# A change to a kernel

A Trainium2 kernel in Tile. Each change is traced through the code before it is run; then its result is given, and at the end why.

## The inputs

From the reference program:

~~~python
kernel_name = 'mk_flamingo_gated_d4_seqx_r8_5b54b5'
~~~

The reference program's inputs, by name, type and shape:

~~~text
x: float32 [32, 128, 128]
ctx_2048: float32 [32, 128, 256]
itok_Bx1_68_817: int32 [32, 1]
mask_BxS2_ik0: int32 [32, 128]
mask_BxS2_if0: int32 [32, 128]
g_xattn: float32 [4]
g_ffn: float32 [4]
L0_xattn_b: float32 [128]
L0_ffn_w1_w: float32 [512, 128]
L0_ffn_w1_s: float32 [512]
L0_ffn_w2_w: float32 [512, 128]
L0_ffn_w2_s: float32 [512]
L0_ffn_h1_w: float32 [512, 512]
L0_ffn_h1_s: float32 [512]
L0_ffn_h2_w: float32 [512, 512]
L0_ffn_h2_s: float32 [512]
L0_ffn_w3_w: float32 [128, 512]
L0_ffn_w3_s: float32 [128]
L1_xattn_w_qkv: float32 [384, 128]
L1_xattn_w_proj: float32 [128, 128]
L1_xattn_b_proj: float32 [128]
L1_ffn_g1: float32 [128]
L1_ffn_g2: float32 [128]
L1_ffn_w_down: float32 [128, 64]
L1_ffn_wq: float32 [64, 64]
L1_ffn_wk: float32 [64, 64]
L1_ffn_wv: float32 [64, 64]
L1_ffn_w_up: float32 [64, 128]
L1_ffn_router_w: float32 [128, 8]
L1_ffn_w1: float32 [8, 128, 256]
L1_ffn_w2: float32 [8, 256, 128]
L1_ffn_w3: float32 [8, 128, 256]
L2_xattn_b: float32 [1]
L2_ffn_gamma: float32 [128]
L2_ffn_beta: float32 [128]
L2_ffn_Wg: float32 [8, 128]
L2_ffn_bg: float32 [8]
L2_ffn_W1: float32 [8, 512, 128]
L2_ffn_b1: float32 [8, 512]
L2_ffn_W2: float32 [8, 128, 512]
L2_ffn_b2: float32 [8, 128]
L3_xattn_W_in: float32 [128, 128]
L3_xattn_b_in: float32 [128]
L3_xattn_g_res: float32 [128]
L3_xattn_g_init: float32 [256]
L3_ffn_w_gate: float32 [512, 128]
L3_ffn_w_up: float32 [512, 128]
L3_ffn_w_down: float32 [128, 512]
~~~

## The kernel

This version passes the check below. Parts that the changes do not touch are left out, as marked.

~~~python
import math
from contextlib import ExitStack
from itertools import chain
import ml_dtypes
import numpy as np
import concourse.bass as bass
import concourse.tile as tile
from concourse import mybir
from concourse._compat import with_exitstack
F32 = mybir.dt.float32
F32R = mybir.dt.float32r
BF = mybir.dt.bfloat16
# ... lines 13 to 16 left out
PSUM = bass.MemoryType.PSUM
DRAM = bass.MemoryType.DRAM
P = 128
NB = 4
E = 8
D = 128
EPS = 1e-5
LOTS = dict(r1=(0, 8, 512), r2=(0, 8, 512))
MAGIC = 12582912.0
class _Cols:
    def __init__(self, **widths):
        self.at, self.n = {}, 0
        for name, w in widths.items():
            self.at[name] = (self.n, w)
            self.n += w
    def __call__(self, t, name, parts=slice(None)):
        a, w = self.at[name]
        return t[parts, a : a + w]
CST = _Cols(
    ident=128, cosq=128, sinq=128, cosk=128, sink=128, iota_s=128, decay=128, tri=128, ones=128,
    iota_p=1, rev=8, **{n: 8 for n in LOTS},
)
CBF = _Cols(ident=128, ones=128, causal=128, tri=128)
COL = _Cols(
    s1=4, s2=4, h1s=4, h2s=4, w3s=1, g1=1, g2=1, gamma=1, beta=1, g_res=1, b=1,
)
ROW = _Cols(g_init=128, b_proj=128, b_in=128, bg=8, gates=8, b=1)
W0 = _Cols(w1=512, w2=512, h1=2048, h2=2048, w3=512)
# ... lines 45 to 49 left out
    first, end, slots = LOTS[lot]
    cap = (end - first) * NB * P
    more = (2 * cap - E) // slots
    return cap, more, E * cap // slots + more + 1
@with_exitstack
def tile_flamingo_gated(
    ctx: ExitStack,
    tc: tile.TileContext,
    x: bass.AP,
    ctx_kT: bass.AP,
    ctx_all: bass.AP,
    seq_len: bass.AP,
    mask: bass.AP,
    patch_lens: bass.AP,
    cst_d: bass.AP,
    cbf_d: bass.AP,
    col_d: bass.AP,
    row_d: bass.AP,
    w0_d: bass.AP,
    wa_d: bass.AP,
    e1_d: bass.AP,
    e2_d: bass.AP,
    w3_d: bass.AP,
    wg_d: bass.AP,
    out: bass.AP,
):
    nc = tc.nc
# ... lines 77 to 113 stand in the diff
    ones_b = CBF(cbf, "ones")
    iota_p = CST(cst, "iota_p")
# ... lines 116 to 133 stand in the diff
        nc.vector.tensor_copy(mid, scratch)
# ... lines 135 to 147 stand in the diff
            flat(out), lhsT=ones_b[0:3, :], rhs=three[:, None, a - at : a - at + w].to_broadcast([3, NB, w]),
# ... lines 149 to 166 stand in the diff
        nc.gpsimd.tensor_tensor(r, r, m05.to_broadcast([P, NB]), ALU.pow)
        return r
    def moments(pool, *parts):
        n = len(parts)
        st = pool.tile([P, NB, n, 6], F32, tag="bst", name="bst")
        mv = pool.tile([P, NB, 2], F32, tag="bmv", name="bmv", bufs=3)
        for b in range(NB):
            for i, a in enumerate(parts):
                nc.vector.bn_stats(out=st[:, b, i], in_=a[:, b, :])
        for b in range(NB):
            nc.vector.bn_aggr(out=mv[:, b], in_=st[:, b].rearrange("p i s -> p (i s)"))
        return mv
    def bc(a, n=D):
        return a[:, :, None].to_broadcast([a.shape[0], a.shape[1], n])
    def rms_scale(pool, *parts):
        mv = moments(pool, *parts)
        ms = pool.tile([P, NB], F32, tag="st", name="ms")
        nc.vector.tensor_tensor(ms, mv[:, :, 0], mv[:, :, 0], ALU.mult)
        nc.vector.tensor_tensor(ms, ms, mv[:, :, 1], ALU.add)
        return rsqrt(pool, ms)
    def scaled(out, a, mv, r, halves=False):
        for b in range(NB):
            to, of = out[:, b, :], a[:, b, :]
            if halves:
                to = to.rearrange("p (e h d) -> p e h d", e=2, d=8)
                of = of.rearrange("p (h e d) -> p e h d", e=2, d=8)
            nc.vector.tensor_scalar(to, of, mv[:, b, 0:1], r[:, b : b + 1], ALU.subtract, ALU.mult)
    def layernorm(pool, a, tag="y", bufs=None, halves=False, again=None, behind=None):
        mv = moments(pool, a)
        if again:
            w = pool.tile([P, 2, NB], F32, tag="w2", name="w2")
            nc.vector.tensor_scalar(w[:, 0], mv[:, :, 1], EPS, None, ALU.add)
            nc.vector.tensor_scalar(w[:, 1], mv[:, :, 1], 1.0 + EPS, EPS * EPS, ALU.mult, ALU.add)
            w2 = w.rearrange("p i b -> p (i b)")
            nc.gpsimd.tensor_tensor(w2, w2, m05.to_broadcast([P, 2 * NB]), ALU.pow)
# ... lines 202 to 207 left out
        if tag:
            y = pool.tile([P, NB, D], F32, tag=tag, name="y", bufs=bufs)
# ... lines 210 to 212 left out
        h = pool.tile([P, NB, D], F32, tag=again, name="h")
        scaled(h, a, mv, r2)
        return y, h
    def transposed(psum, a, n=D, bufs=None):
        tp = psum.tile([P, NB, P], F32, tag="tp", name="tp", bufs=bufs)
        for b in range(NB):
            nc.tensor.transpose(tp[:n, b, :], a[:, b, :], ident)
        return tp[:n]
    def flat(a):
        return a.rearrange("p b s -> p (b s)")
    def add_gated(xg, i, res):
        nc.vector.scalar_tensor_tensor(flat(xg), flat(res), gates[:, i : i + 1], flat(xg), ALU.mult, ALU.add)
    def augmented(pool, src, H, dv, tag, engine):
        va = pool.tile([P, NB, H, dv + 1], F32, tag=tag, name=tag, bufs=3)
        engine(va[:, :, :, 0:dv], src.rearrange("p b (h d) -> p b h d", h=H))
        nc.gpsimd.memset(va[:, :, :, dv : dv + 1], 1.0)
        return va
    def parts_of(pool, src, H, name, query, scale=None):
        n = src.shape[0]
        d = n // H
        hml = pool.tile([P, 3, NB * P], BF, tag="hml", name="hml")[:n]
        whole = pool.tile([P, NB * P], F32, tag="whole", name="whole", bufs=1)[:n]
        rest = pool.tile([P, NB * P], F32, tag="rest", name="rest", bufs=1)[:n]
        if scale is None:
            nc.scalar.copy(whole, src)
        else:
            nc.scalar.mul(whole, src, scale)
        nc.gpsimd.tensor_copy(hml[:, 0], whole)
        nc.vector.tensor_tensor(rest, whole, hml[:, 0], ALU.subtract)
        nc.gpsimd.tensor_copy(hml[:, 1], rest)
        nc.vector.tensor_tensor(hml[:, 2], rest, hml[:, 1], ALU.subtract)
        if query:
            t = dram.tile([d, 3, H, NB * P], BF, name=name)
            for c in range(3):
                nc.sync.dma_start(out=t[:, c].rearrange("d h n -> h d n"), in_=hml[:, c])
        else:
            t = dram.tile([H, d, 3, 3 * NB * P], BF, name=name)
            nc.sync.dma_start(
                out=t.rearrange("h d a n -> (h d) a n"),
                in_=hml.rearrange("p c n -> p (c n)")[:, None, :].to_broadcast([n, 3, 3 * NB * P]),
# ... lines 253 to 268 stand in the diff
        def take(self):
            i = self.at % len(self.tiles)
            self.at += 1
            for rows, value in self.readied.pop(i, []):
                nc.gpsimd.memset(self.tiles[i].rearrange("p m b k -> p (m b k)")[rows], value)
            return self.tiles[i]
    class Stacks:
        def __init__(self, H, d, queries, keys, bias=None, readied=()):
            self.bias, self.slots, self.readied = bias, [queries] + keys, readied
            self.H, self.halves = H, max(1, d // 8)
            self.d = d // self.halves
            self.ahead = {}
        def load(self, n, parts, at, group):
            t = self.slots[n].take()
            heads = slice(0, 9 * self.d)
            for e in range(self.halves):
                dst = t[heads, 4 * e : 4 * (e + 1)]
                if n == 0:
                    first = (self.H * e + 4 * at) * NB * P
                    src = parts.rearrange("d c h n -> (d c) (h n)")[:, first : first + 4 * NB * P]
                    nc.sync.dma_start(
                        out=dst.rearrange("p m b k -> p (m b k)"),
                        in_=src[:, None, :].to_broadcast([3 * self.d, 3, 4 * NB * P]),
                    )
                else:
                    src = parts.rearrange("(h e) d a (c n) -> e (d a c) h n", e=self.halves, n=NB * P)[e]
                    nc.sync.dma_start(
                        out=dst.rearrange("p m b k -> p m (b k)"), in_=src[:, 4 * at : 4 * (at + 1)]
                    )
            if n and self.bias:
                rows = bias_rows[self.bias][:, group * NB * P : (group + 1) * NB * P]
                nc.sync.dma_start(
                    out=t[72:75, 0:4].rearrange("p m b k -> p m (b k)"),
                    in_=rows[:, None, :].to_broadcast([3, 4, NB * P]),
                )
            return t
        def loads(self, group, q, keys, at):
            for slots, rows, value in self.readied:
                slots.ready(rows, value)
            self.readied = ()
            return self.load(0, q, at, group), [self.load(i + 1, k, at, group) for i, k in enumerate(keys)]
# ... lines 310 to 314 left out
    class Pipe:
        AHEAD = 4
        def __init__(self):
            self.todo, self.last, self.afters, self.place, self.fill = [], None, [], [[]], []
            self.fills = [(self.fill, 1)]
            self.owed = [0, 0]
        def run(self, parts, before, after):
            for weights, products in parts:
                self.todo.append([weights, products, None])
# ... lines 324 to 326 left out
            for _ in before:
                pass
        @staticmethod
        def advance(queue):
            if queue:
                try:
                    next(queue[0])
                except StopIteration:
                    queue.pop(0)
# ... lines 336 to 341 left out
        def turn(self, ahead):
            self.place.append(to_place[:])
            to_place.clear()
            place = self.place.pop(0)
# ... lines 346 to 348 left out
            to_finish.clear()
            if len(self.todo) > ahead:
                self.todo[0][0]()
            if self.last:
                _, products, after = self.last
                products()
                if after:
                    self.afters.append(after())
            self.last = self.todo.pop(0) if len(self.todo) > ahead else None
# ... lines 358 to 362 left out
        def flush(self):
# ... lines 364 to 367 left out
            to_finish.clear()
# ... lines 369 to 377 left out
    def attention(banks, r, g, q, keys, values, o, following=None, causal=False):
        pool, psum, avs, n_weights = banks
        n_keys = len(keys)
        n_units = r.H // 4
        dv = values[0].shape[-1] - 1
        loaded = r.ahead
# ... lines 384 to 388 left out
        def product(dst, stat, mov, b, start, whole):
            n = r.halves
            for h in range(4):
                for e in range(n):
                    rows = slice(0, P if whole and e == n - 1 else 96)
# ... lines 394 to 397 left out
        def unit(u):
            state = {}
            def maxima(bp):
# ... lines 401 to 430 left out
                if bp == 1:
# ... lines 432 to 434 left out
                    rest = pool.tile([P, 16], F32, tag="mrest", name="mrest")
                    split3(negp[:, 0], negp[:, 1], negp[:, 2], whole, rest)
                    to_place.append(lambda: placed(negp, dq))
            def placed(negp, dq):
                tp = psum.tile([48, P], BF, tag="tp", name="tpn")
                nc.tensor.transpose(tp, negp.rearrange("p c x -> p (c x)"), ident_b)
                rows = pool.tile([48, P], BF, tag="mrows", name="mrows")
# ... lines 442 to 478 left out
            def normalized(ot):
                tp = psum.tile([P, NB, 4, 32], F32, tag="tp", name="tpo")
# ... lines 481 to 494 left out
    class Routes:
        def __init__(self, keep, name):
            self.name = name
            self.begin, end, self.slots = LOTS[name]
            self.cap, self.more, self.blocks = _room(name)
            self.slot = keep.tile([P, end - self.begin, 2, NB], I32, name=f"slot_{name}")
            self.weight = keep.tile([P, end - self.begin, 2, NB], F32, name=f"weight_{name}")
            self.done = False
            self.total = keep.tile([P, E], BF, name=f"total_{name}")
            nc.vector.memset(self.total, 0.0)
            self.room = dram.tile([self.blocks, P, self.slots // P * D], F32, name=f"by_expert_{name}")
            n = 2048 // self.slots
            clear.extend(self.room[i : min(i + n, self.blocks)] for i in range(0, self.blocks, n))
        def rows(self):
# ... lines 509 to 513 left out
        def store(self, rows, slots):
            ins = nc.gpsimd.indirect_dma_start(
# ... lines 516 to 519 left out
        def take(self, pool, psum, g, logits, rows, gate, eps):
# ... lines 521 to 555 left out
            pos = psum.tile([P, NB, E], F32, tag="tp", name="pos")
            nc.tensor.matmul(flat(pos), lhsT=CBF(cbf, "tri"), rhs=flat(mine), start=True, stop=False)
            nc.tensor.matmul(flat(pos), lhsT=ones_b, rhs=flat(before), start=False, stop=True)
            at = t("t_at")
# ... lines 560 to 577 left out
        def tables(self, pool, psum):
            n = self.more
            cnt = psum.tile([E, 1], F32, tag="tp", name="cnt")
# ... lines 581 to 586 left out
            pe = psum.tile([1, 2, E], F32, tag="tp", name="pe")
# ... lines 588 to 595 left out
            row = pool.tile([1, 3, n], F32, tag="row", name="row", bufs=1)
# ... lines 597 to 606 left out
        def run(self, pool, psum, weights, cols, turned, hidden, n_f, finish, spare=1):
# ... lines 608 to 620 left out
            def load(i):
                block, e = static(i) if i < E else dynamic(i - E)
                w = pool.tile([P, cols.n], F32, tag="w", name="w", bufs=3)
                nc.sync.dma_start(out=w, in_=weights[e].rearrange("o p n -> (o p) n"))
                xt = pool.tile([P, n_c, D], F32, tag="xt", name="xt", bufs=2 + spare)
                ins = nc.sync.dma_start(
                    out=xt.rearrange("p c d -> p (c d)"), in_=self.room[block].rearrange("o p n -> (o p) n")
                )
                self.apart(ins, "tiles", "no two tiles share a block")
                return block, w, xt
            def turn(a):
                tp = psum.tile([P, n_c, P], F32, tag="tp", name="tpe")
                for c in range(n_c):
                    nc.tensor.transpose(tp[:, c, :], a[:, c, :], ident)
                return tp
            def first(i):
                block, w, xt = loaded.pop(i)
                xT = pool.tile([P, self.slots], F32, tag="xT", name="xT")
                turned(xT, flat(turn(xt)))
                return block, w, hidden(w, xT)
            def second(block, w, hid):
                y = psum.tile([P, self.slots], F32, tag="y", name="ye")
                w2 = cols(w, "w2").rearrange("p (f d) -> p f d", d=D)
# ... lines 644 to 648 left out
            def third(block, yT):
                yt = pool.tile([P, n_c, D], F32, tag="yt", name="yt")
                nc.vector.tensor_copy(yt, turn(yT))
                ins = nc.sync.dma_start(out=self.room[block].rearrange("o p n -> (o p) n"), in_=flat(yt))
                self.apart(ins, "tiles", "no two tiles share a block")
            n = E + self.more
            loaded = {0: load(0), 1: load(1)}
            yield
            hid, done = first(0), None
            table = self.tables(pool, psum)
            yield
            for i in range(n):
                if i + 2 < n:
                    loaded[i + 2] = load(i + 2)
# ... lines 663 to 667 left out
                yield
            third(*done)
            self.done = True
        def fetch(self, pool, g, bufs=2):
            g -= self.begin
            got = pool.tile([P, 2, NB, D], F32, tag="got", name="got", bufs=bufs)
            def one(b, k):
                ins = nc.gpsimd.indirect_dma_start(
                    out=got[:, k, b, :], out_offset=None, in_=self.rows(),
                    in_offset=bass.IndirectOffsetOnAxis(ap=self.slot[:, g, k, b : b + 1], axis=0),
                )
                tc.keep_in_program_order(ins)
            to_fetch.extend(lambda b=b, k=k: one(b, k) for b in range(NB) for k in range(2))
            return got
        def add(self, g, got):
            for b in range(NB):
                for k in range(2):
                    nc.vector.scalar_tensor_tensor(
                        xs[g][:, b, :], got[:, k, b, :], self.weight[:, g - self.begin, k, b : b + 1], xs[g][:, b, :],
                        ALU.mult, ALU.add,
                    )
    class Layer:
        def __init__(self, stacks, before, given, after, causal=False):
            self.stacks, self.before, self.given, self.after, self.causal = stacks, before, given, after, causal
        def begin(self, g):
            q, keys, _, _ = self.given(g)
            self.stacks.ahead[0] = self.stacks.loads(g, q, keys, 0)
    def attend(pipe, banks, jobs):
# ... lines 696 to 699 left out
        for _ in layer.before(g):
            pass
        for i, (layer, g) in enumerate(jobs):
# ... lines 703 to 705 left out
            parts = attention(
                banks, layer.stacks, g, *layer.given(g), (lambda: then.begin(n)) if then else None, layer.causal
            )
            pipe.run(parts, then.before(n) if then else iter(()), lambda layer=layer, g=g: layer.after(g))
        pipe.drain()
    def shared(pool):
        class psum:
            @staticmethod
            def tile(shape, dtype, tag=None, name=None, bufs=None):
                return pool.tile(shape, dtype, tag="h", name=name)
        return psum
    def attention_pools(stack, name, bufs, n_weights):
        pool = stack.enter_context(tc.tile_pool(name=name, bufs=2))
        stack.enter_context(nc.allow_low_precision(reason="exact parts"))
        psum = stack.enter_context(tc.tile_pool(name=f"{name}_ps", bufs=bufs, space=PSUM))
        avs = []
        for i in range(bufs):
            av = psum.tile([P, 512], F32, name=f"av{i}", bufs=1)
            nc.vector.memset(av, 0.0)
            avs.append(av)
        return pool, psum, avs, n_weights
    def mlp_pools(stack, name):
        pool = stack.enter_context(tc.tile_pool(name=name, bufs=2))
        psum = stack.enter_context(tc.tile_pool(name=f"{name}_ps", bufs=2, space=PSUM))
        return pool, psum
    def values_of(pool, g):
        v = pool.tile([P, NB, D], F32, tag="v", name="v", bufs=1)
        nc.sync.dma_start(out=v, in_=ctx_all[g * NB : (g + 1) * NB, :, D:].rearrange("b s d -> s b d"))
        return v
    ctx_keys = []
# ... lines 736 to 742 stand in the diff
        psum_h = stack.enter_context(tc.tile_pool(name="f0_ps", bufs=2, space=PSUM))
# ... lines 744 to 750 stand in the diff
            h1 = W0(w0, "h1").rearrange("p (c o) -> p c o", c=4)
            h2 = W0(w0, "h2").rearrange("p (c o) -> p c o", c=4)
            w3 = W0(w0, "w3").rearrange("p (c o) -> p c o", c=4)
            zeros = mlp.tile([P, 512], F32, name="zeros")
            nc.gpsimd.memset(zeros, 0.0)
# ... lines 756 to 773 stand in the diff
                xT = mlp.tile([P, NB * P], F32, tag="xT", name="xT")
                nc.vector.tensor_copy(xT, flat(transposed(psum, y)))
                h = mlp.tile([P, 4, 512], F32, tag="h", name="h", bufs=2)
                for f in range(4):
                    fs = slice(f * P, (f + 1) * P)
                    p1 = psum_h.tile([P, 512], F32, tag="h", name="p1")
                    nc.tensor.matmul(p1, lhsT=W0(w0, "w1")[:, fs], rhs=xT, start=True, stop=True)
                    p2 = psum_h.tile([P, 512], F32, tag="h", name="p2")
                    nc.tensor.matmul(p2, lhsT=W0(w0, "w2")[:, fs], rhs=xT, start=True, stop=True)
                    sil = mlp.tile([P, 512], F32, tag="sil", name="sil", bufs=2)
                    nc.scalar.activation(sil, p1, AF.Silu, scale=COL(col, "s1")[:, f : f + 1])
                    nc.vector.scalar_tensor_tensor(
                        h[:, f, :], p2, COL(col, "s2")[:, f : f + 1], sil, ALU.mult, ALU.mult
                    )
                    if f % 2:
                        cleared()
                        yield
                for wt, sc in ((h1, "h1s"), (h2, "h2s")):
                    hn = mlp.tile([P, 4, 512], F32, tag="h", name="hn", bufs=2)
                    for f in range(4):
                        ph = psum_h.tile([P, 512], F32, tag="h", name="ph")
                        for c in range(4):
                            nc.tensor.matmul(
                                ph, lhsT=wt[:, c, f * P : (f + 1) * P], rhs=h[:, c, :], start=c == 0, stop=c == 3
                            )
                        nc.scalar.activation(hn[:, f, :], ph, AF.Gelu, scale=COL(col, sc)[:, f : f + 1])
                        cleared()
                        yield
# ... lines 802 to 805 left out
                t = pool.tile([P, NB, P], F32, tag="scr", name="t")
                nc.scalar.mul(flat(t), po, COL(col, "w3s"))
                add_gated(xs[g], 4, transposed(psum, t))
                done.add(g)
            def after(g):
                add_gated(xs[g], 0, at.pop(g)[-1])
                pipe.fill.append(mlp0(g))
                return
                yield
            return Layer(stacks, before, lambda g: at[g], after)
        done = set()
        def layer1():
            stacks = Stacks(16, 8, queries, [keys0, keys1], readied=[(queries, slice(64, 96), 0.0)])
            qkv = WA(wa, "qkv")
            at = {}
            def before(g):
                while g not in done:
                    pipe.advance(pipe.fill)
                y = layernorm(pool, xs[g], bufs=3)
                yield
                xT = pool.tile([P, NB, P], F32, tag="xT", name="xT", bufs=1)
                nc.scalar.copy(xT, transposed(psum, y))
                yield
                pq = psum.tile([P, NB, P], F32, name="pq")
                nc.tensor.matmul(flat(pq), lhsT=qkv[:, 0:128], rhs=flat(xT), start=True, stop=True)
                q = parts_of(pool, flat(pq), 16, f"q1_{g}", True, 8 ** -0.5)
                yield
                pk = psum.tile([P, NB, P], F32, name="pk")
                nc.tensor.matmul(flat(pk), lhsT=qkv[:, 128:256], rhs=flat(xT), start=True, stop=True)
                k = parts_of(pool, flat(pk), 16, f"k1_{g}", False)
                yield
                pv = psum.tile([P, NB, D], F32, name="pv")
                for b in range(NB):
                    nc.tensor.matmul(pv[:, b, :], lhsT=xT[:, b, :], rhs=qkv[:, 256:384], start=True, stop=True)
                va = augmented(pool, pv, 16, 8, "va", nc.scalar.copy)
                vc = augmented(pool, values_of(pool, g), 16, 8, "vc", nc.gpsimd.tensor_copy)
                o = pool.tile([P, NB, D], F32, tag="o", name="o", bufs=3)
                at[g] = q, [ctx_keys[g], k], [vc, va], o
            def after(g):
                o = at.pop(g)[-1]
                oT = pool.tile([P, NB, P], F32, tag="oT", name="oT", bufs=1)
                nc.scalar.copy(oT, transposed(psum, o))
                yield
                po = psum.tile([P, NB, D], F32, name="po")
                with_bias(po, "b_proj")
                for b in range(NB):
                    nc.tensor.matmul(
                        po[:, b, :], lhsT=oT[:, b, :], rhs=WA(wa, "proj"), start=False, stop=b == NB - 1,
                        skip_group_check=True,
                    )
                add_gated(xs[g], 1, po)
                done.add(8 + g)
            return Layer(stacks, before, lambda g: at[g], after)
        def layer1f():
            cleared = [(keys1, slice(i, i + 32), 0.0) for i in (32, 64)]
            stacks = Stacks(16, 4, queries, [keys1], readied=cleared)
            at = {}
            def before(g):
                while 8 + g not in done:
                    pipe.advance(pipe.afters)
                y, h = layernorm(pool, xs[g], bufs=3, again="scr")
                yield
                hT = pool.tile([P, NB, P], F32, tag="scr", name="hT")
                nc.scalar.mul(hT, transposed(psum, h), COL(col, "g1"))
                pc = psum.tile([P, NB, P], F32, name="pc")
                nc.tensor.matmul(flat(pc)[0:64], lhsT=WA(wa, "down"), rhs=flat(hT), start=True, stop=True)
                cT = pool.tile([64, NB, P], F32, tag="cT", name="cT", bufs=1)
                nc.scalar.copy(cT, pc[0:64])
                yield
                rot = {}
                for n in "qk":
                    ts = []
                    for wn, tab in ((n, "cos"), (n + "s", "sin")):
                        pr = psum.tile([P, NB, P], F32, name="pr")[0:64]
                        nc.tensor.matmul(
                            flat(pr), lhsT=WA(wa, wn, slice(0, 64)), rhs=flat(cT), start=True, stop=True
                        )
                        t = pool.tile([P, NB, P], F32, tag="scr", name="rt")[0:64]
                        nc.vector.tensor_tensor(
                            t, pr, CST(cst, tab + n)[0:64, None, :].to_broadcast([64, NB, P]), ALU.mult
                        )
                        ts.append(t)
# ... lines 888 to 890 left out
                    yield
                pv = psum.tile([P, NB, P], F32, name="pv")
                for b in range(NB):
                    nc.tensor.matmul(
                        pv[:, b, 0:64], lhsT=cT[:, b, :], rhs=WA(wa, "v", slice(0, 64)), start=True, stop=True
                    )
                va = augmented(pool, pv[:, :, 0:64], 16, 4, "va", nc.scalar.copy)
                o = pool.tile([P, NB, 64], F32, tag="o", name="o", bufs=3)
                at[g] = rot["q"], [rot["k"]], [va], o, y
            def after(g):
                _, _, _, o, y = at.pop(g)
                oT = pool.tile([64, NB, P], F32, tag="oT", name="oT", bufs=1)
                nc.scalar.copy(oT, transposed(psum, o, 64))
                po = psum.tile([P, NB, D], F32, name="po")
                for b in range(NB):
                    nc.tensor.matmul(
                        po[:, b, :], lhsT=oT[:, b, :], rhs=WA(wa, "up", slice(0, 64)), start=True, stop=True
                    )
                x1 = pool.tile([P, NB, D], F32, tag="x1", name="x1", bufs=1)
                nc.vector.tensor_tensor(x1, po, y, ALU.add)
                add_gated(xs[g], 5, x1)
                yield
                t = pool.tile([P, NB, D], F32, tag="ta", name="t")
                nc.vector.tensor_tensor(t, x1, bc(rms_scale(pool, x1)), ALU.mult)
                yield
                tT = pool.tile([P, NB, P], F32, tag="scr", name="tT")
                nc.scalar.mul(tT, transposed(psum, t), COL(col, "g2"))
                pl = psum.tile([P, NB, 8], F32, name="pl")
                for b in range(NB):
                    nc.tensor.matmul(pl[:, b, :], lhsT=tT[:, b, :], rhs=WA(wa, "router"), start=True, stop=True)
                yield from routes1.take(pool, psum, g, pl, t, 5, 0.0)
            return Layer(stacks, before, lambda g: at[g][:4], after, causal=True)
        layers = layer0(), layer1(), layer1f()
        attend(pipe, banks, [(layer, g) for layer in layers for g in range(NG)])
    tail = ctx.enter_context(tc.tile_pool(name="tail", bufs=1))
    w3 = tail.tile([P, W3.n], F32, name="w3")
    nc.sync.dma_start(out=w3, in_=w3_d)
    depool = [dram.tile([P, NB * D], F32, name=f"depool{g}") for g in range(NG)]
    winv = tail.tile([P, 3], F32, name="winv")
# ... lines 930 to 937 stand in the diff
                nc.scalar.mul(xT, tp, COL(col, "g2"))
            def swiglu(w, xT):
                hid = pool.tile([P, 2, 512], F32, tag="hid", name="hid", bufs=3)
                for f in range(2):
                    fs = slice(f * P, (f + 1) * P)
                    p1 = psum.tile([P, 512], F32, tag="h", name="p1", bufs=3)
                    nc.tensor.matmul(p1, lhsT=E1(w, "w1")[:, fs], rhs=xT, start=True, stop=True)
                    p3 = psum.tile([P, 512], F32, tag="h", name="p3", bufs=3)
                    nc.tensor.matmul(p3, lhsT=E1(w, "w3")[:, fs], rhs=xT, start=True, stop=True)
                    sil = pool.tile([P, 512], F32, tag="sil", name="sil", bufs=3)
                    nc.scalar.activation(sil, p1, AF.Silu)
                    nc.vector.tensor_tensor(hid[:, f, :], p3, sil, ALU.mult)
                return hid
            def finish(yT, w, y):
                nc.scalar.copy(yT, y)
            for _ in routes1.run(pool, psum, e1_d, E1, turned, swiglu, 2, finish):
                pass
        with ExitStack() as stack:
            pool, psum_a, avs, _ = attention_pools(stack, "a2", 1, 4)
            psum_h = stack.enter_context(tc.tile_pool(name="beside_ps", bufs=3, space=PSUM))
            psum = shared(psum_h)
            class apart:
                @staticmethod
                def tile(shape, dtype, tag=None, name=None, bufs=None):
                    return (psum_a if tag == "sc" else psum).tile(shape, dtype, tag=tag, name=name, bufs=bufs)
            banks = pool, apart, avs, 4
            pipe = Pipe()
            stacks = Stacks(8, 16, queries, [keys], "bias2")
            at2, gots = {}, {}
            def last_layer():
                lens = pool.tile([P, B], F32, tag="lens", name="lens", bufs=1)
                nc.vector.tensor_copy(lens, lens_i)
                pe = psum.tile([P, B], F32, tag="tp", name="pe")
                nc.tensor.matmul(pe, lhsT=CST(cst, "tri"), rhs=lens, start=True, stop=True)
                ends = pool.tile([P, B], F32, tag="ends", name="ends", bufs=1)
                nc.vector.tensor_scalar(ends, pe, -1.0, None, ALU.add)
                wrap = pool.tile([P, B], F32, tag="wrap", name="wrap", bufs=1)
                nc.vector.tensor_scalar(wrap, ends, 0.0, float(P), ALU.is_lt, ALU.mult)
                nc.vector.tensor_tensor(ends, ends, wrap, ALU.add)
                bound = pool.tile([P, B], BF, tag="bound", name="bound", bufs=1)
                yield
                for g in range(NG):
                    bs = slice(g * NB, (g + 1) * NB)
                    hot = pool.tile([P, NB, P], BF, tag="hot", name="hot", bufs=1)
                    nc.vector.tensor_tensor(
                        hot, CST(cst, "iota_s")[:, None, :].to_broadcast([P, NB, P]), bc(ends[:, bs], P), ALU.is_equal,
                    )
                    ck = pool.tile([P, NB, D], F32, tag="ck", name="ck", bufs=1)
                    nc.sync.dma_start(out=ck, in_=ctx_all[bs, :, 0:D].rearrange("b s d -> s b d"))
                    cnt = psum.tile([P, NB], F32, tag="tp", name="cnt")
# ... lines 988 to 991 left out
                    nc.vector.tensor_scalar(bound[:, bs], cnt, 1.0, None, ALU.min)
                    r = rms_scale(pool, ck, values_of(pool, g))
                    nc.vector.tensor_tensor(ck, ck, bc(r), ALU.mult)
                    nc.gpsimd.tensor_tensor(
                        ck, ck, ROW(row, "g_init")[:, None, :].to_broadcast([P, NB, D]), ALU.mult
                    )
                    yield
                    pd = psum.tile([P, NB, D], F32, tag="tp", name="pd")
                    nc.tensor.matmul(flat(pd), lhsT=CST(cst, "decay"), rhs=flat(ck), start=True, stop=True)
                    dep = pool.tile([P, NB, D], F32, tag="dep", name="dep", bufs=1)
                    nc.scalar.copy(dep, pd)
                    pg = psum.tile([P, NB, P], F32, tag="tp", name="pg")
                    for b in range(NB):
                        at = g * NB + b
                        nc.tensor.matmul(
                            pg[:, b, :], lhsT=bound[:, at : at + 1].to_broadcast([P, P]), rhs=CBF(cbf, "tri"),
# ... lines 1008 to 1011 left out
                    nc.vector.tensor_scalar(flat(pick), flat(pick), float(P - 1), iota_p, ALU.min, ALU.is_equal)
                    yield
                    po = psum.tile([P, NB, D], F32, tag="tp", name="pdp")
# ... lines 1015 to 1020 left out
                    nc.scalar.copy(dep, po)
                    nc.sync.dma_start(out=depool[g], in_=flat(dep))
                    yield
# ... lines 1024 to 1029 left out
                pm = psum.tile([P, 3], F32, tag="tp", name="pm")
                nc.tensor.matmul(pm, lhsT=ones, rhs=sums, start=True, stop=True)
                wsc = pool.tile([P, 3], F32, tag="wsc", name="wsc", bufs=1)
                nc.vector.tensor_scalar(wsc, pm, 1.0 / (D * 512), 1e-5, ALU.mult, ALU.max)
                nc.vector.reciprocal(wsc, wsc)
                nc.vector.reciprocal(winv, wsc)
                yield
                for i, n in enumerate(names):
                    t = pool.tile([P, 512], F32, tag="pick", name="wt", bufs=1)
                    nc.vector.tensor_scalar(t, W3(w3, n), wsc[:, i : i + 1], MAGIC, ALU.mult, ALU.add)
                    nc.vector.tensor_scalar(t, t, -MAGIC, -1.0, ALU.add, ALU.max)
                    nc.vector.tensor_scalar(wq[n], t, 1.0, None, ALU.min)
                    yield
            pipe.fill.append(last_layer())
            def before(g):
# ... lines 1045 to 1047 left out
                routes1.add(g, gots.pop(g))
                y = layernorm(pool, xs[g], halves=True)
                yield
                q = parts_of(pool, flat(transposed(psum, y)), 16, f"q2_{g}", True, 0.25)
                va = augmented(pool, values_of(pool, g), 8, 16, "va", nc.gpsimd.tensor_copy)
                o = pool.tile([P, NB, D], F32, tag="o", name="o", bufs=3)
                at2[g] = q, [ctx_keys[g]], [va], o
                if g + 1 < NG:
# ... lines 1056 to 1065 left out
                pl = psum.tile([P, NB, 8], F32, tag="tp", name="pl")
# ... lines 1067 to 1091 left out
    with ExitStack() as stack:
        stack.enter_context(nc.allow_low_precision(reason="small integers, exact in bfloat16"))
        pool, psum = mlp_pools(stack, "f3")
# ... lines 1095 to 1128 left out
        def first(g):
            y = layernorm(pool, xs[g], behind=lambda: move(to_fetch))
            q, inv = quantized(y, D, "x")
            tp = psum.tile([P, NB, P], BF, tag="tp", name="tpq")
# ... lines 1133 to 1152 left out
        def second(g, h):
            q, inv = quantized(h, 512, "h")
            hT = pool.tile([P, NB, 4, P], BF, tag="hT", name="hT")
            for b in range(NB):
                tp = psum.tile([P, 4, P], BF, tag="tp", name="tph")
# ... lines 1158 to 1167 left out
            t = pool.tile([P, NB, D], F32, tag="scr", name="t")
# ... lines 1169 to 1186 left out
def _constants():
# ... lines 1188 to 1200 left out
    parts = dict(
        ident=np.eye(P), cosq=0.5 * cos, sinq=0.5 * sin, cosk=cos, sink=sin,
        iota_s=np.tile(p, (P, 1)), decay=decay, tri=tri, ones=np.ones((P, P)), iota_p=p[:, None],
        rev=np.tile(8 - np.arange(8), (P, 1)),
        **{n: np.tile(_room(n)[0] * np.arange(E) - 1, (P, 1)) for n in LOTS},
    )
    cst = np.concatenate([np.asarray(parts[n], np.float32) for n in CST.at], axis=1)
    later = np.where(p[None, :] > p[:, None], -1e30, 0.0)
    parts = dict(
        ident=np.eye(P), ones=np.ones((P, P)),
        causal=later, tri=tri,
    )
    cbf = np.concatenate([np.asarray(parts[n], np.float32).astype(bf) for n in CBF.at], axis=1)
    return cst, cbf
def _layout(i):
# ... lines 1216 to 1220 left out
    def rows(a):
# ... lines 1222 to 1225 left out
        return np.ascontiguousarray(np.concatenate([rows(parts[n]) for n in cols.at], axis=1))
    row = np.concatenate([
# ... lines 1228 to 1230 left out
    cst, cbf = _constants()
    ctx = i["ctx_2048"]
    return dict(
        x=i["x"],
        ctx_kT=ctx[:, :, :D].transpose(2, 0, 1),
        ctx_all=ctx,
        seq_len=i["itok_Bx1_68_817"].reshape(-1),
        mask=i["mask_BxS2_ik0"].T,
        patch_lens=i["mask_BxS2_if0"].T,
        cst=cst,
        cbf=cbf,
        col=pack(
            COL, s1=column(i["L0_ffn_w1_s"]), s2=column(i["L0_ffn_w2_s"]), h1s=column(i["L0_ffn_h1_s"]),
# ... lines 1244 to 1248 left out
        row=row,
        w0=pack(
            W0, w1=i["L0_ffn_w1_w"].T, w2=i["L0_ffn_w2_w"].T, h1=by_chunk(i["L0_ffn_h1_w"].T),
            h2=by_chunk(i["L0_ffn_h2_w"].T), w3=by_chunk(i["L0_ffn_w3_w"].T),
        ),
        wa=pack(
# ... lines 1255 to 1274 left out
        wg=i["L2_ffn_Wg"].T,
    )
def kernel(**inputs):
# ... lines 1278 to 1281 left out
    for name, a in _layout({k: np.asarray(v) for k, v in inputs.items()}).items():
        a = np.ascontiguousarray(a)
        arrays[f"in_{name}_dram"] = a
        args.append(nc.dram_tensor(f"in_{name}_dram", a.shape, mybir.dt.from_np(a.dtype), kind="ExternalInput").ap())
    args.append(nc.dram_tensor("out_0_dram", inputs["x"].shape, F32, kind="ExternalOutput").ap())
# ... lines 1287 to 1290 left out
~~~

## The check

Each version is built for the chip and then run in the instruction-level simulator with its race detector on. The run must end, and the outputs must be finite and agree with the reference within bounds. A version can fail by a data race, a semaphore race, a deadlock, NaN or inf, wrong values, a read of memory that it has not written, or a refusal by the build. The simulator fills memory that was never written with NaN and refuses most reads of bytes that still belong to an earlier tile. Tile gives a tile its slot at its first write; tiles of one tag take their slots in the order in which the code first writes them, while other ready work may be reordered; a deadlock over slots is found when the kernel is built.

## Change 1, to the kernel above

~~~diff
--- before.py
+++ after.py
@@ -77,37 +77,36 @@
     B = x.shape[0]
     NG = B // NB
     cp = ctx.enter_context(tc.tile_pool(name="const", bufs=1))
+    cst = cp.tile([P, CST.n], F32, name="cst")
     row = cp.tile([P, ROW.n], F32, name="row")
-    nc.sync.dma_start(out=row, in_=row_d.partition_broadcast(P))
     seq_i = cp.tile([P, B], I32, name="seq_i")
-    nc.sync.dma_start(out=seq_i, in_=seq_len.partition_broadcast(P))
-    cst = cp.tile([P, CST.n], F32, name="cst")
-    nc.sync.dma_start(out=cst, in_=cst_d)
     col = cp.tile([P, COL.n], F32, name="col")
-    nc.sync.dma_start(out=col, in_=col_d)
     cbf = cp.tile([P, CBF.n], BF, name="cbf")
-    nc.sync.dma_start(out=cbf, in_=cbf_d)
     dram = ctx.enter_context(tc.tile_pool(name="stacks", bufs=1, space=DRAM))
     xs = []
     for g in range(NG):
-        bs = slice(g * NB, (g + 1) * NB)
-        xg = cp.tile([P, NB, D], F32, name=f"x{g}")
-        nc.sync.dma_start(out=xg, in_=x[bs].rearrange("b s d -> s b d"))
-        xs.append(xg)
-    def load_weights(stack, cols, src, names, label):
-        wp = stack.enter_context(tc.tile_pool(name=label, bufs=1))
-        t = wp.tile([P, cols.n], F32, name=label)
-        for name in names:
-            nc.sync.dma_start(out=cols(t, name), in_=cols(src, name))
-        return t
+        xs.append(cp.tile([P, NB, D], F32, name=f"x{g}"))
+    def load_tokens(g):
+        return nc.sync.dma_start(out=xs[g], in_=x[g * NB : (g + 1) * NB].rearrange("b s d -> s b d"))
+    load_tokens(0)
+    nc.sync.dma_start(out=cst, in_=cst_d)
     wa = cp.tile([P, WA.n], F32, name="wa")
-    nc.sync.dma_start(out=wa, in_=wa_d)
     wg = cp.tile([P, 8], F32, name="wg")
-    nc.sync.dma_start(out=wg, in_=wg_d)
     mask_i = cp.tile([P, B], I32, name="mask_i")
-    nc.sync.dma_start(out=mask_i, in_=mask)
     lens_i = cp.tile([P, B], I32, name="lens_i")
-    nc.sync.dma_start(out=lens_i, in_=patch_lens)
+    def small_loads():
+        nc.sync.dma_start(out=row, in_=row_d.partition_broadcast(P))
+        nc.sync.dma_start(out=seq_i, in_=seq_len.partition_broadcast(P))
+        nc.sync.dma_start(out=col, in_=col_d)
+        nc.sync.dma_start(out=cbf, in_=cbf_d)
+        nc.sync.dma_start(out=mask_i, in_=mask)
+    def later_loads():
+        for ins in (
+            [nc.sync.dma_start(out=W0(w0, name), in_=W0(w0_d, name)) for name in W0.at]
+            + [nc.sync.dma_start(out=wa, in_=wa_d), nc.sync.dma_start(out=wg, in_=wg_d)]
+            + [nc.sync.dma_start(out=lens_i, in_=patch_lens)]
+        ):
+            pass
     ident = CST(cst, "ident")
     ones = CST(cst, "ones")
     ident_b = CBF(cbf, "ident")
@@ -116,18 +115,12 @@
     ones_row = ones[0:1, :]
     m05 = cp.tile([P, 1], F32, name="m05")
     nc.vector.memset(m05, -0.5)
+    twice = cp.tile([P, 2], F32, name="twice")
+    nc.vector.memset(twice[:, 0:1], 0.0)
+    nc.vector.memset(twice[:, 1:2], float(np.uint32(0x3F803F80).view(np.float32)))
     gates = cp.tile([P, 8], F32, name="gates")
-    nc.scalar.activation(gates, ROW(row, "gates"), AF.Tanh)
     negps = [cp.tile([P, 3, 16], BF, name=f"negp{i}") for i in range(2)]
     n_units_seen, n_avs = [0], [0]
-    bias0 = cp.tile([P, B], F32, name="bias0")
-    nc.vector.tensor_copy(bias0, seq_i)
-    nc.vector.tensor_scalar(bias0, bias0, iota_p, -1e12, ALU.is_le, ALU.mult)
-    nc.vector.tensor_scalar(bias0, bias0, COL(col, "b"), None, ALU.add)
-    bias2 = cp.tile([P, B], F32, name="bias2")
-    nc.vector.tensor_copy(bias2, mask_i)
-    nc.vector.tensor_scalar(bias2, bias2, 1e30, -1e30, ALU.mult, ALU.add)
-    nc.vector.tensor_scalar(bias2, bias2, ROW(row, "b"), None, ALU.add)
     def split3(hi, mid, lo, src, scratch):
         nc.vector.tensor_copy(hi, src)
         nc.vector.tensor_tensor(scratch, src, hi, ALU.subtract)
@@ -135,13 +128,6 @@
         nc.vector.tensor_tensor(lo, scratch, mid, ALU.subtract)
     at = ROW.at["b_proj"][0]
     three = cp.tile([3, 264], BF, name="three")
-    with tc.tile_pool(name="prep3", bufs=1) as pp:
-        hml = pp.tile([3, 3, 264], BF, name="hml3")
-        rest = pp.tile([3, 264], F32, name="rest3")
-        split3(hml[:, 0], hml[:, 1], hml[:, 2], row[0:3, at : at + 264], rest)
-        nc.vector.tensor_scalar(three, hml[:, 0], ident[0:3, 0:1], None, ALU.mult)
-        for i in (1, 2):
-            nc.vector.scalar_tensor_tensor(three, hml[:, i], ident[0:3, i : i + 1], three, ALU.mult, ALU.add)
     def with_bias(out, name):
         a, w = ROW.at[name]
         nc.tensor.matmul(
@@ -149,18 +135,34 @@
             start=True, stop=False, skip_group_check=True,
         )
     bias_rows = {}
-    with tc.tile_pool(name="prep", bufs=1) as pp, tc.tile_pool(name="prep_ps", bufs=2, space=PSUM) as ppp:
-        for name, bias in (("bias0", bias0), ("bias2", bias2)):
-            parts = pp.tile([P, 3, B], BF, tag=f"parts_{name}", name=f"parts_{name}")
-            rest = pp.tile([P, B], F32, tag="rest", name=f"rest_{name}")
-            split3(parts[:, 0], parts[:, 1], parts[:, 2], bias, rest)
-            tp = ppp.tile([3 * B, P], BF, tag="tp", name=f"tp_{name}")
-            nc.tensor.transpose(tp, parts.rearrange("p a b -> p (a b)"), ident_b)
-            rows = pp.tile([3 * B, P], BF, tag=f"rows_{name}", name=f"rows_{name}")
-            nc.vector.tensor_copy(rows, tp)
-            kept = dram.tile([3, B * P], BF, name=f"kept_{name}")
-            nc.sync.dma_start(out=kept.rearrange("a (b k) -> (a b) k", k=P), in_=rows)
-            bias_rows[name] = kept
+    def prepare_keys(pool, psum, name):
+        bias = pool.tile([P, B], F32, tag="kbias", bufs=1, name=name)
+        if name == "bias0":
+            nc.vector.tensor_copy(bias, seq_i)
+            nc.vector.tensor_scalar(bias, bias, iota_p, -1e12, ALU.is_le, ALU.mult)
+            nc.vector.tensor_scalar(bias, bias, COL(col, "b"), None, ALU.add)
+        else:
+            nc.vector.tensor_copy(bias, mask_i)
+            nc.vector.tensor_scalar(bias, bias, 1e30, -1e30, ALU.mult, ALU.add)
+            nc.vector.tensor_scalar(bias, bias, ROW(row, "b"), None, ALU.add)
+        parts = pool.tile([P, 3, B], BF, tag="kparts", bufs=1, name=f"parts_{name}")
+        rest = pool.tile([P, B], F32, tag="krest", bufs=1, name=f"rest_{name}")
+        split3(parts[:, 0], parts[:, 1], parts[:, 2], bias, rest)
+        tp = psum.tile([3 * B, P], BF, tag="tp", name=f"tp_{name}")
+        nc.tensor.transpose(tp, parts.rearrange("p a b -> p (a b)"), ident_b)
+        rows = pool.tile([3 * B, P], BF, tag="krows", bufs=1, name=f"rows_{name}")
+        nc.vector.tensor_copy(rows, tp)
+        kept = dram.tile([3, B * P], BF, name=f"kept_{name}")
+        nc.sync.dma_start(out=kept.rearrange("a (b k) -> (a b) k", k=P), in_=rows)
+        bias_rows[name] = kept
+    def prepare_columns(pool):
+        nc.scalar.activation(gates, ROW(row, "gates"), AF.Tanh)
+        hml = pool.tile([P, 512], F32, tag="scr", name="hml3")[0:3].bitcast(BF)[:, 0:792].rearrange("p (c n) -> p c n", c=3)
+        rest = pool.tile([P, 512], F32, tag="scr", name="rest3")[0:3, 0:264]
+        split3(hml[:, 0], hml[:, 1], hml[:, 2], row[0:3, at : at + 264], rest)
+        nc.vector.tensor_scalar(three, hml[:, 0], ident[0:3, 0:1], None, ALU.mult)
+        for i in (1, 2):
+            nc.vector.scalar_tensor_tensor(three, hml[:, i], ident[0:3, i : i + 1], three, ALU.mult, ALU.add)
     def rsqrt(pool, v, eps=EPS):
         r = pool.tile([P, NB], F32, tag="r", name="r", bufs=4)
         nc.vector.tensor_scalar(r, v, eps, None, ALU.add)
@@ -253,16 +255,21 @@
             )
         return t
     class Slots:
-        def __init__(self, pool, name, n, blocks=4, ones=(96, 99), engines=(nc.vector, nc.gpsimd)):
+        def __init__(self, pool, name, n, blocks=4, ones=(96, 99), clear="copies"):
             self.at, self.tiles, self.readied = 0, [], {}
             for i in range(n):
                 t = pool.tile([P, blocks, NB, P], BF, name=f"stack_{name}{i}", bufs=1)
-                eng = engines[i % len(engines)]
                 rows = t.rearrange("p m b k -> p (m b k)")
-                eng.memset(rows, 0.0)
-                if ones:
-                    eng.memset(rows[ones[0] : ones[1]], 1.0)
                 self.tiles.append(t)
+                if clear == "copies":
+                    for part, c in ((slice(0, P), 0), (slice(*ones), 1)):
+                        to = rows[part].bitcast(F32)
+                        nc.scalar.copy(to, twice[part, c : c + 1].to_broadcast(list(to.shape)))
+                elif clear == "pool":
+                    nc.gpsimd.memset(rows, 0.0)
+                    nc.gpsimd.memset(rows[ones[0] : ones[1]], 1.0)
+                else:
+                    self.readied[i] = [(slice(0, P), 0.0), (slice(*ones), 1.0)]
         def ready(self, rows, value):
             for i in range(len(self.tiles)):
                 self.readied.setdefault(i, []).append((rows, value))
@@ -736,7 +743,7 @@
     clear = []
     routes1, routes2 = Routes(cp, "r1"), Routes(cp, "r2")
     with ExitStack() as stack:
-        w0 = load_weights(stack, W0, w0_d, W0.at, "w0")
+        w0 = stack.enter_context(tc.tile_pool(name="w0", bufs=1)).tile([P, W0.n], F32, name="w0")
         banks = attention_pools(stack, "s1", 1, 6)
         pool = banks[0]
         mlp = stack.enter_context(tc.tile_pool(name="f0", bufs=1))
@@ -744,7 +751,7 @@
         psum = shared(psum_h)
         pipe = Pipe()
         queries = Slots(pool, "q", 4, ones=(64, 96))
-        keys0, keys1 = Slots(pool, "k", 4), Slots(pool, "l", 4)
+        keys0, keys1 = Slots(pool, "k", 4), Slots(pool, "l", 4, clear=None)
         def layer0():
             stacks = Stacks(16, 8, queries, [keys0], "bias0")
             at = {}
@@ -756,18 +763,39 @@
             def cleared():
                 if clear:
                     t = clear.pop(0).rearrange("n p m -> p n m")
-                    nc.sync.dma_start(out=t, in_=zeros[:, None, 0 : t.shape[2]].to_broadcast(list(t.shape)))
+                    ins = nc.sync.dma_start(out=t, in_=zeros[:, None, 0 : t.shape[2]].to_broadcast(list(t.shape)))
+                    tc.keep_in_program_order(ins)
+            loaded = {}
+            def load(g):
+                kT = pool.tile([P, NB * P], F32, tag=("xT", "oT")[g % 2], name="kT", bufs=1)
+                nc.sync.dma_start(out=kT, in_=ctx_kT[:, g * NB : (g + 1) * NB, :])
+                loaded[g] = kT
             def before(g):
+                if g == 0:
+                    load(0)
+                    small_loads()
+                    load_tokens(1)
+                    load(1)
                 y = layernorm(pool, xs[g], bufs=3)
-                kT = pool.tile([P, NB * P], F32, tag="xT", name="kT", bufs=1)
-                nc.sync.dma_start(out=kT, in_=ctx_kT[:, g * NB : (g + 1) * NB, :])
+                kT = loaded.pop(g)
                 yield
                 q = parts_of(pool, flat(transposed(psum, y)), 16, f"q0_{g}", True, 8 ** -0.5)
                 k = parts_of(pool, kT, 16, f"k0_{g}", False)
                 ctx_keys.append(k)
+                if g == 0:
+                    prepare_keys(pool, psum, "bias0")
                 va = augmented(pool, values_of(pool, g), 16, 8, "va", nc.gpsimd.tensor_copy)
                 o = pool.tile([P, NB, D], F32, tag="o", name="o", bufs=3)
                 at[g] = q, [k], [va], o
+                if g == 0:
+                    prepare_columns(pool)
+                yield
+                if g + 2 < NG:
+                    load_tokens(g + 2)
+                    load(g + 2)
+                if g == 1:
+                    prepare_keys(pool, psum, "bias2")
+                    later_loads()
             def mlp0(g):
                 y = layernorm(pool, xs[g], bufs=3)
                 yield
@@ -930,8 +958,8 @@
     wq = {n: tail.tile([P, 512], BF, name=f"wq_{n}") for n in ("gate", "up", "down")}
     with ExitStack() as outer:
         slots2 = outer.enter_context(tc.tile_pool(name="slots2", bufs=1))
-        queries = Slots(slots2, "q2", 4, 8, (64, 96), (nc.gpsimd,))
-        keys = Slots(slots2, "k2", 4, 8, engines=(nc.gpsimd,))
+        queries = Slots(slots2, "q2", 4, 8, (64, 96), "pool")
+        keys = Slots(slots2, "k2", 4, 8, clear="pool")
         with ExitStack() as stack:
             pool, psum = mlp_pools(stack, "f1")
             def turned(xT, tp):
~~~

### Trace

1. The hunks in the diff's order.
 - Prologue: `cst`, `row`, `seq_i`, `col`, `cbf`, `wa`, `wg`, `mask_i`, `lens_i` and `xs[g]` keep their tiles in `cp`. Only `xs[0]` and `cst` load at once. The rest move into `load_tokens`, `small_loads` and `later_loads`.
 - `twice` [128,2] is added; `gates`, `bias0` and `bias2` are no longer computed here.
 - The `prep3` and `prep` pools go. `prepare_columns` uses tag `scr`; `prepare_keys` uses tags `kbias`, `kparts`, `krest`, `krows` and a PSUM `tp`.
 - `Slots` gains `clear`: ScalarE copies, GpSimd memsets, or memsets at the first `take`.
 - `w0` is allocated without loads, and `keys1` gets `clear=None`.
 - Layer 0: `cleared` pins its DMA; `load(g)` alternates tags `xT` and `oT`; `before` gains a yield and the moved calls.
 - The `slots2` calls get the new arguments.

2. Is every `xs[g]` written before it is read? `load_tokens(0)` is in the prologue. `before(0)` calls `load_tokens(1)`, then at its end `load_tokens(2)`. `before(g)` calls `load_tokens(g + 2)`, so `before(3)` loads 5 and `before(5)` loads 7, the last under `g + 2 < NG` with NG = 8. Each group's first `layernorm(pool, xs[g])` sits in a later `before`. `attend` exhausts the first generator with `for _ in layer.before(g): pass`, and `run` exhausts later ones with `for _ in before:`. All eight are covered.

3. Do the small loads precede their readers? In `before(0)`, `small_loads()` comes before `layernorm`. `prepare_keys(pool, psum, "bias0")` reads `seq_i`, `iota_p` (from `cst`), `COL(col, "b")` and `ident_b` (from `cbf`), all issued above it. `prepare_columns` reads `row` and `ident`. `bias2` in `before(1)` reads `mask_i` and `row`. Tile adds the waits from the access history, so different queues do not matter. Closed.

4. Does the MLP read `w0` before `later_loads` has written it? The name is a closure, bound by `w0 = stack.enter_context(...)` before any generator runs. The loads are in the last part of `before(1)`. `mlp0(0)` is appended by `after(0)`, which `turn` calls only after job 0's last entry leaves `todo`. With `H = 16`, `n_units` is 4 and `AHEAD` is 4. The pop needs `len(self.todo) > ahead`, so job 0's last entry, newest in `todo`, is still queued at the end of `run` for job 0. That same `run` exhausts `before(1)`. The exact turn calls are left out, but the printed depth and the exhausting loop put the loads first. The list covers all of `W0.at`, so all 5632 columns are written. `wa` is first read in layer 1, `wg` and `lens_i` later still.

5. Does the new yield starve `begin`? `Layer.begin(g)` needs `at[g]`. The old generator set it on its second `next`; so does the new one, which then yields. The third step only adds loads and `bias2`. The call count that reaches `at[g]` is unchanged.

6. Can `xT`/`oT` with `bufs=1` lock up? Trip 0: `load(0)` takes `xT`, `load(1)` takes `oT`. kT0 is read only by `nc.scalar.copy(whole, src)` in `before(0)`; after that `load(2)` takes `xT`. Trip 1: kT1 is read, then `load(3)` takes `oT`. Middle trip 4: kT4 is consumed, then `load(6)` takes `xT`. Last load: `load(7)` in `before(5)`, consumed in `before(7)`. Layer 1 then uses `xT` in its `before` and `oT` in its `after`, both emitted after `before(7)`. No release depends on an instruction emitted after the next claim, so the order in the code is always executable. `mlp0`'s own `xT` belongs to pool `mlp`.

7. `prepare_columns`: `hml` is a [128,512] F32 `scr` tile cut to 3 partitions and viewed as 1024 BF columns. It uses 792 = 3·264, so `hml[:, c]` is [3,264] as before. `rest` is a second `scr` tile, and the pool has two buffers. Both are finished when the function ends; later claimants are `mlp0`'s `t` and layer 1f. The outer `at` is 128, since `b_proj` follows `g_init`; layer 0's `at = {}` is local to `layer0` and does not reach `prepare_columns`. 128 + 264 = 392 ends exactly at `bg`. `three` is first read by `with_bias` in layer 1, `gates` by `add_gated` in an `after`. Closed.

8. `prepare_keys`: the PSUM tile [96,128] BF goes through `shared` to tag `h` of `f0_ps`, 256 bytes per partition, within one bank. Its one reader is `nc.vector.tensor_copy(rows, tp)`, which frees it. The transpose's output is unit-step with even runs, the form for which the Trainium skill's PSUM page says each element lands in place. `bias_rows["bias0"]` exists before any `Stacks.load`, and `bias2` exists long before pool `a2`. The single-buffer `k*` tags are reused only by `bias2`, after all of `bias0`'s readers in the code.

9. Are the ScalarE fills right? `rows` is [128,2048] BF, so the F32 view has 1024 columns, and the broadcast source has the same shape. Column 0 is 0.0. Column 1 has bits 0x3F803F80, two BF 1.0 halves, a normal finite fp32 number. `nc.scalar.copy` from fp32 to fp32 computes in fp32, so the bits survive. Output is in SBUF. For `queries` the parts are all rows, then 64:96; for `keys0`, all rows, then 96:99. Both `twice` columns were memset before any `Slots`. Overlapping writes go in emitted order through Tile's WAW tracking.

10. Is `keys1` ever read uncleared? With `clear=None`, `readied[i]` holds zero for all rows and then one for 96:99. `take` pops and memsets the full tile on GpSimd before it returns it, and `load` then writes rows 0:72. Layer 1 takes four per group over eight groups, so all four tiles are cleared there. Layer 1f's `ready` then appends the 32 and 64 entries to fresh lists through `setdefault`. If one were still pending, the append would follow the clear, also correct. Rows 72:75 carry no bias there, because layer 1 has none, and are zero.

11. Remaining items. `Slots(slots2, "q2", 4, 8, (64, 96), "pool")` maps to blocks 8, ones (64, 96), clear "pool"; `keys` keeps ones (96, 99). The parameter `clear` hides the outer list only inside `__init__`, while `Routes` still extends the list. `tc.keep_in_program_order(ins)` already takes a DMA instruction in `fetch`. Pinning to the emitted order cannot close a cycle when the emitted order respects every dependency. SBUF growth is under 1 KiB against the removed `bias0` and `bias2`.

12. Weighing. No read was found ahead of its write, no slot cycle, no illegal operand. The riskiest new access is `mlp0`'s read of `w0`; it is closed by `len(self.todo) > ahead` together with the exhausting `for _ in before:`. Residual doubt lies in the left-out `Pipe` lines and in the bitcast views at build. The forecast is that the version passes.

Verdict before the run: it passes the check (chance of passing: 84 in 100).

### Result

The version passed the check.

## Why change 1 passed

A near version deadlocked:

~~~text
DeadlockException: Deadlock detected!
Tile y_1948 (needed by I-1949, InstTensorScalarPtr from kernel.py::195) is waiting for a slot of tag 'y' (without tag= or offset=, a tile's tag is its name) of pool 's1' (bufs=3); all of that tag's slots are held by y_1026, y_1472, y_1524.
Tile kT_1161 (needed by I-1162, InstDMACopy from kernel.py::771) is waiting for a slot of tag 'oT' of pool 's1' (bufs=1); all of that tag's slots are held by kT_339.
Tile kT_1634 (needed by I-1635, InstDMACopy from kernel.py::771) is waiting for a slot of tag 'xT' of pool 's1' (bufs=1); all of that tag's slots are held by kT_700.
[cut]
~~~

From that version to this one:

~~~diff
--- before.py
+++ after.py
@@ -107,5 +107,5 @@
             + [nc.sync.dma_start(out=lens_i, in_=patch_lens)]
         ):
-            tc.keep_in_program_order(ins)
+            pass
     ident = CST(cst, "ident")
     ones = CST(cst, "ones")
~~~

The near version's message names the single-slot `xT`/`oT` tags and the three `y` slots of pool `s1`. In emitted order each `load(g + 2)` follows the last reader of the tile it replaces: `parts_of(pool, kT, 16, f"k0_{g}", False)` copies `kT` into `whole`, and only then does `load(g + 2)` claim that tag.

The near version emits the same instructions in the same order. The shown difference is that `later_loads` called `tc.keep_in_program_order(ins)` on the `w0`, `wa`, `wg` and `lens_i` loads; `pass` leaves them free to be reordered. With the pins, the message has `kT_1161` waiting for `oT` held by `kT_339`, `kT_1634` waiting for `xT` held by `kT_700`, and `y_1948` waiting on three held `y` slots. By the load sequence these `kT` tiles are likely groups 5, 3, 6 and 4.

So the message with the one-line difference shows that the pins closed the cycle. The message is cut and names no pinned load, so the full cycle is not established. The passing version still pins `cleared`, and its build found no cycle.

On a chip. No chip run of this version is shown, and a pass in the simulator leaves that open.

The trace in hindsight. The forecast was right. Steps 2, 3 and 6 decided it: loads precede readers, and each `kT` is consumed before its tag is claimed again. One step does not cover the near version. Step 11: "Pinning to the emitted order cannot close a cycle when the emitted order respects every dependency". The near version has the same emitted order, and pinning `later_loads` deadlocked, but its pins were called only after the whole list of loads was traced, not right after each load as in `cleared`. The passing of this version covers the remaining pins only, not that general claim. Step 4 rested on left-out `Pipe` lines. The result settles the doubts over those lines and the bitcast views for the simulator.

To carry over. When loads are pinned with `tc.keep_in_program_order`, check when it is called: an emitted order that is executable does not by itself show that pins called only after a whole list of loads is traced are free of a deadlock.
